# A change to a kernel

A Trainium2 kernel in raw Bass. Each change is traced through the code before it is run; then its result is given, and at the end why.

## The inputs

From the reference program:

~~~python
kernel_name = 'mk_adj_preln_d4_adj_256_5be0ea'
~~~

The reference program's inputs, by name, type and shape:

~~~text
x: float32 [4096, 256]
adj: int32 [4096, 4096]
L0_gnn_W: float32 [256, 256]
L0_gnn_a: float32 [4, 128]
L1_gnn_W: float32 [256, 256]
L1_gnn_a: float32 [512, 1]
L2_gnn_weights: float32 [4, 256, 64]
L2_gnn_biases: float32 [4, 64]
L2_gnn_phis: float32 [4, 128, 1]
L3_gnn_Wq: float32 [256, 256]
L3_gnn_bq: float32 [256]
L3_gnn_Wk: float32 [256, 256]
L3_gnn_bk: float32 [256]
L3_gnn_Wv: float32 [256, 256]
L3_gnn_bv: float32 [256]
~~~

## The kernel

This version passes the check below. Parts that the changes do not touch are left out, as marked.

~~~python
import concourse.bass as bass
from concourse import mybir
from contextlib import ExitStack
F32 = mybir.dt.float32
BF16 = mybir.dt.bfloat16
FP8 = mybir.dt.float8e4
I32 = mybir.dt.int32
I16 = mybir.dt.int16
ALU = mybir.AluOpType
ACT = mybir.ActivationFunctionType
AX = mybir.AxisListType.X
P = 128
N = 4096
D = 256
T = N // P
SLOTS = 24
KT = 10
EC = KT * P
FW = 1296
EPS = 1e-5
SEG = -1e38
# ... lines 22 to 27 stand in the diff
class Layer:
    def __init__(self, n, heads, slope, big):
        self.n, self.heads, self.slope, self.big = n, heads, slope, big
        self.hd = D // heads
        self.cols = 2 * D if n == 3 else D + heads
        self.row = D + heads + SLOTS // 2 if n == 0 else self.cols
LAYERS = [Layer(0, 4, 0.2, 1e30), Layer(1, 1, 0.01, 9e15), Layer(2, 4, 0.2, 1e9), Layer(3, 4, None, None)]
class Sem:
    def __init__(self, handle):
        self.h, self.n = handle, 0
class Queues:
    def __init__(self):
        self.q = {e: [] for e in ENGINES}
    def put(self, eng, fn, *waits, sem=None, by=1):
        self.q[eng].append((fn, waits, sem, by))
        if sem is not None:
            sem.n += by
            return sem, sem.n
    def emit(self, eng, e, i=None, per=None):
        seen = {}
        for fn, waits, sem, by in self.q[eng]:
# ... lines 49 to 60 left out
            if sem is not None:
                ins.then_inc(sem.h, by)
def wide(ap, axis, n):
    a = ap.unsqueeze(axis)
    shape = list(a.shape)
    shape[axis] = n
    return a.to_broadcast(shape)
def last_of(*instructions):
    return instructions[-1]
class Dense:
    def __init__(self, nc, ctx, io, sems):
        self.nc, self.io, self.sems = nc, io, sems
        self.phases = []
        sb = lambda n, s, d=F32: ctx.enter_context(nc.sbuf_tensor("d_" + n, s, d))
# ... lines 75 to 80 left out
        self.cols = sb("cols", [P, N])
        self.v = sb("v", [P, T, D])
        self.kt = sb("kt", [P, 2, N])
        self.ident = sb("ident", [P, P])
        self.one = sb("one", [1, P])
        self.rowid = sb("rowid", [P, 1])
        self.wx = sb("wx", [P, 2, 3 * D])
        self.bx = sb("bx", [1, 3 * D])
# ... lines 89 to 91 left out
        self.hT = sb("hT", [P, 2, P])
        self.pr = sb("pr", [P, 3 * D])
        self.qT = sb("qT", [P, 2, P])
        self.y = sb("y", [P, D])
        self.st = sb("st", [P, 16])
        self.s = sb("s", [P, 4])
        self.xd = [io["x"]] + [dr(f"x{n}", [N, D]) for n in range(1, 4)] + [io["out"]]
        self.vd, self.hd = dr("vd", [N, D]), dr("hd", [N, D])
# ... lines 100 to 102 left out
    def begin(self):
        self.Q, self.at, self.before = Queues(), None, {s: s.n for s in self.sems.values()}
    def step(self, eng, fn, dma=False):
        self.at = self.Q.put(eng, fn, self.at, sem=self.sems["dma" if dma else eng], by=16 if dma else 1)
    def end(self, n):
        per = {s: s.n - self.before[s] for s in self.before}
# ... lines 109 to 115 left out
        for Q, n, per, final in self.phases:
# ... lines 117 to 125 left out
    def load(self, out, src):
        self.step("scalar", lambda e, i=None: e.dma_start(out, src(i) if callable(src) else src,
                                                       allow_slow_non_contiguous=True), dma=True)
    def store(self, dst, src):
        self.step("scalar", lambda e, i=None: e.dma_start(dst(i) if callable(dst) else dst, src,
                                                       allow_slow_non_contiguous=True), dma=True)
    def rows(self, dram):
        return lambda i: dram[bass.ds(i * P, P), :]
    def weights(self, L):
        io, wx, ab, bx = self.io, self.wx, self.ab, self.bx
        H, hd = L.heads, L.hd
        load_weights(L, io, wx, ab, bx, self.load)
        if L.n == 3:
            return
        for s in (1, 0):
            dst = D + (H if s == 0 else 0)
            self.step("vector", lambda e, i=None, s=s: e.tensor_tensor(
                self.c16[:, 0:2 * D].rearrange("p (k n) -> p k n", k=2), wx[:, :, 0:D],
                wide(ab[:, s, :], 1, 2), ALU.mult))
            self.step("vector", lambda e, i=None, dst=dst: e.tensor_reduce(
                wx[:, :, dst:dst + H], self.c16[:, 0:2 * D].rearrange("p (k h d) -> p k h d", k=2, h=H), AX, ALU.add))
            if L.n == 2:
                self.step("vector", lambda e, i=None, s=s: e.tensor_tensor(
                    self.c16[0:1, 0:D], bx[0:1, 0:D], ab[0:1, s, :], ALU.mult))
                self.step("vector", lambda e, i=None, dst=dst: e.tensor_reduce(
                    bx[0:1, dst:dst + H], self.c16[0:1, 0:D].rearrange("p (h d) -> p h d", h=H), AX, ALU.add))
    def prologue(self, L, ps):
        st, x, h, pr = self.st, self.x, self.h, self.pr
        H = L.heads
# ... lines 155 to 166 left out
        cols = 3 * D if L.n == 3 else D + 2 * H
# ... lines 168 to 193 left out
    def attend(self, L, ps):
        H, hd = L.heads, L.hd
        c16, a16, mk, st, y, x = self.c16, self.a16, self.mk, self.st, self.y, self.x
# ... lines 197 to 202 left out
        V = lambda fn: self.step("vector", fn)
# ... lines 204 to 274 left out
        for L in LAYERS:
# ... lines 276 to 301 left out
class Sparse:
    def __init__(self, nc, ctx, io, ps):
        self.nc, self.io, self.ps = nc, io, ps
        self.Q = Queues()
        sem = lambda n: Sem(ctx.enter_context(nc.semaphore("s_" + n)))
        self.sv, self.ss, self.sp, self.sg = sem("v"), sem("s"), sem("p"), sem("g")
        self.s_adj = [sem(f"adj{n}") for n in range(3)]
        self.s_x = [sem(f"x{n}") for n in range(8)]
        self.s_w = sem("w")
        self.s_lst, self.s_sym = sem("lst"), sem("sym")
        self.s_flag = sem("flag")
        self.s_seg = sem("seg")
        self.s_d0 = [sem("d00"), sem("d01")]
        self.s_tab = [sem("tab0"), sem("tab1")]
        self.s_qst = [sem("qs0"), sem("qs1")]
        self.s_qld = [sem("ql0"), sem("ql1")]
        self.s_gat = [sem("gat0"), sem("gat1")]
        self.s_out = sem("out")
        dr = lambda n, s, d=F32: nc.dram_tensor("s_" + n, s, d).ap()
        self.flag_d, self.sym_d = dr("flag", [1, 1], I32), dr("sym", [1, 1], I32)
        self.seg_d = dr("segments", [T, FW], BF16)
        self.tab_d = [dr(f"tab{L.n}", [N, L.row]) for L in LAYERS]
        self.q_d = dr("q", [N, 3 * D], BF16)
# ... lines 325 to 331 stand in the diff
        self.lst = ji[:].rearrange("p (t s) -> p t s", t=T)
        self.irel, self.idx = (ji[:, T * KT * n:T * KT * (n + 1)].rearrange("p (t k) -> p t k", t=T) for n in range(2))
        self.idx = self.idx.bitcast(I32)
        self.wx, self.bx = sb("wx", [P, 2, 3 * D + 8]), sb("bx", [1, 3 * D + 8])
        self.tb = sb("tb", [P, 4 * 264])
        self.hb = sb("hb", [P, 2, D])
        self.hT = sb("hT", [P, 2, 2, P])
        self.stat = sb("stat", [P, 64])
        self.si = [sb(f"si{n}", [P, T, 4], BF16) for n in range(3)]
        self.sr = sb("sr", [P, 16])
        self.tmp = sb("tmp", [P, 2, 512])
        self.qs = sb("qs", [P, 2, 3 * D], BF16)
        with ExitStack() as own:
            s2 = lambda n, s, d=F32: sb(n, s, d, own)
            self.adj, self.ks = s2("adj", [P, 3, N], I32), s2("ks", [P, 2, N], I32)
            self.key, self.junk = s2("key", [P, N], I32), s2("junk", [P, N], mybir.dt.uint8)
            self.deg = s2("deg", [P, T])
            early = self.qs[:].rearrange("p b n -> p (b n)").bitcast(F32)
            self.cand = early[:, 0:256].rearrange("p (c n) -> p c n", c=2)
            self.cand2 = early[:, 256:384]
            self.lst16 = early[:, 0:T * SLOTS // 2]
            self.met = self.qs[:].rearrange("p b n -> p (b n)")[:, 0:40 * SLOTS]
# ... lines 354 to 369 stand in the diff
            self.sc, self.sc2 = s2("sc", [P, 160]), s2("sc2", [P, 192])
            self.y = s2("y", [P, D])
            self.em = s2("em", [P, D])
            self.rc = s2("rc", [P, 2, 4])
            self.own, self.hit = s2("own", [P, 2, 40]), s2("hit", [P, 40])
            self.missed = s2("missed", [P, 16])
            self.qr = s2("qr", [P, D])
    def V(self, fn, *w):
        return self.Q.put("vector", fn, *w, (self.sv, self.sv.n - 1), sem=self.sv)
    def S_(self, fn, *w):
        return self.Q.put("scalar", fn, *w, (self.ss, self.ss.n - 1), sem=self.ss)
    def PE(self, fn, *w):
# ... lines 382 to 389 stand in the diff
        ident, ones, iota1 = self.ident, self.ones, self.iota1
        a = self.G(lambda e: e.memset(ident[:], 0.0))
        self.t_ident = self.G(lambda e: e.affine_select(
            out=ident[:], in_=ident[:], compare_op=ALU.not_equal, fill=1.0, base=0, pattern=[[-1, P]],
            channel_multiplier=1), a)
        self.t_ones = self.G(lambda e: e.memset(ones[:], 1.0))
# ... lines 396 to 401 stand in the diff
                                     self.io["x"].rearrange("(t p) d -> p t d", p=P)[:, 4 * g:4 * g + 4, :]))
    def weights(self, L, *free):
        wx, bx, tmp = self.wx, self.bx, self.tmp
        ab = tmp[:, 0, :].rearrange("p (s n) -> p s n", s=2)
        prod = tmp[:, 1, :].rearrange("p (k n) -> p k n", k=2)
        H = L.heads
        w = []
        load_weights(L, self.io, wx, ab, bx, lambda out, src: w.append(self.dma(self.s_w, out, src, *free)))
        t = w[-1]
        if L.n != 3:
            for s in (1, 0):
                dst = D + (H if s == 0 else 0)
                a = self.V(lambda e, s=s: e.tensor_tensor(prod, wx[:, :, 0:D], wide(ab[:, s, :], 1, 2), ALU.mult), t)
                t = self.V(lambda e, dst=dst: e.tensor_reduce(
                    wx[:, :, dst:dst + H], prod.rearrange("p k (h d) -> p k h d", h=H), AX, ALU.add), a)
                if L.n == 2:
                    a = self.V(lambda e, s=s: e.tensor_tensor(prod[0:1, 0, :], bx[0:1, 0:D], ab[0:1, s, :], ALU.mult), t)
                    t = self.V(lambda e, dst=dst: e.tensor_reduce(
                        bx[0:1, dst:dst + H], prod[0:1, 0, :].rearrange("p (h d) -> p h d", h=H), AX, ALU.add), a)
        self.t_w = t
    def find(self, filler):
        adj, ks, key = self.adj, self.ks, self.key
# ... lines 424 to 453 left out
        for _ in chain:
            pass
        self.t_deg = dg
    def bound(self, loads):
        wx, bx, io = self.wx, self.bx, self.io
# ... lines 459 to 464 left out
        V, S_ = self.V, self.S_
# ... lines 466 to 488 left out
    def decide(self):
        lst, deg, sm, ps = self.lst, self.deg, self.small, self.ps
        a = self.V(lambda e: e.tensor_copy(self.lst16.bitcast(I16).rearrange("p (t s) -> p t s", t=T), lst), self.t_lst)
        self.t_lst16 = self.dma(self.s_lst, self.tab_d[0].rearrange("(t p) d -> p t d", p=P)[:, :, D + 4:D + 4 + SLOTS // 2],
                                self.lst16.rearrange("p (t s) -> p t s", t=T), a)
# ... lines 494 to 499 left out
        V = self.V
# ... lines 501 to 511 left out
        d = V(lambda e: e.tensor_tensor(sm[:, 3, :], sm[:, 3, :], sm[:, 2, :], ALU.add), d, b)
        d = V(lambda e: e.reduce_sum(self.stat[:, 63:64], sm[:, 3, :], AX), d)
        d = V(lambda e: e.tensor_tensor(self.stat[0:1, 63:64], self.stat[0:1, 63:64], self.stat[0:1, 61:62], ALU.add),
              d, self.t_bound)
        p = self.PE(lambda e: e.matmul(self.bank(0, 64, 1)[0:1, :], self.stat[:, 63:64], self.ones[:, 0:1], start=True,
                                       stop=True), d, self.t_off)
        self.flag = self.adj[0:1, 1, 0:1]
        f = V(lambda e: e.tensor_scalar(self.flag, self.bank(0, 64, 1)[0:1, :], float(3 * N + 1), None, ALU.is_equal), p)
        self.t_flag = self.dma(self.s_flag, self.flag_d, self.flag, f)
# ... lines 521 to 527 stand in the diff
            e.iota(self.i24[:], [[1, SLOTS]], base=0, channel_multiplier=0, allow_small_or_imprecise_dtypes=True),
            e.iota(rl[:, :, 25:26], [[0, T]], base=1, channel_multiplier=1, allow_small_or_imprecise_dtypes=True)))
        self.t_own = self.G(lambda e: e.iota(self.own[:, 0, :].rearrange("p (t k) -> p t k", t=4), [[P, 4], [0, KT]], base=0,
                                             channel_multiplier=0, allow_small_or_imprecise_dtypes=True), self.t_flag)
        t_end = V(lambda e: e.tensor_tensor(sm[:, 6, :], sm[:, 5, :], self.deg[:], ALU.add), self.t_off)
        t_beg = V(lambda e: e.tensor_scalar(sm[:, 7, :], sm[:, 5, :], -1.0, 0.5, ALU.mult, ALU.add), t_end)
        V(lambda e: e.tensor_copy(rl[:, :, 0:SLOTS], lst[:]), t_c)
        a = V(lambda e: e.tensor_copy(rl[:, :, 24:25], sm[:, 5, :].unsqueeze(2)))
        a = V(lambda e: e.tensor_copy(rh[0][:], rl[:]), a)
# ... lines 537 to 548 stand in the diff
                t = 4 * g + j
                def rows(e, t=t, j=j, h=h):
                    for k in range(KT):
                        for s in range(2):
                            m = e.matmul(self.bank(4 * h + j, 26 * k, 26), ST[:, t, P * k:P * k + P], rh[s][:, t, :],
                                         start=(s == 0), stop=(s == 1))
                    return m
                pe = self.PE(rows, st[t], t_rh, used[h])
            B = ps[:, 2048 * h:2048 * h + 2048].rearrange("p (j n) -> p j n", j=4)[:, :, 0:260].rearrange(
                "p j (k s) -> p j k s", k=KT)
            kk4 = self.kk[:].rearrange("p (j k) -> p j k", j=4)
            eq4 = self.eq[:].rearrange("p (j k) s -> p j k s", j=4)
            a = V(lambda e, B=B, kk4=kk4: e.tensor_tensor(kk4, wide(self.eix[:], 1, 4), B[:, :, :, 24], ALU.subtract), pe)
            b = V(lambda e, B=B, g=g: e.tensor_copy(self.irel[:, 4 * g:4 * g + 4, :], B[:, :, :, 25]))
            a = V(lambda e: e.tensor_tensor(self.eq[:], wide(self.i24[:], 1, 40), wide(self.kk[:], 2, SLOTS),
                                            ALU.is_equal), a)
            a = V(lambda e, B=B, eq4=eq4: e.tensor_tensor(eq4, eq4, B[:, :, :, 0:24], ALU.mult), a)
            used[h] = a
# ... lines 567 to 586 stand in the diff
        H = L.heads
        cols = D + 2 * H
        mv = st[:, 24:32].rearrange("p (j s) -> p j s", j=4)
        f = self.free
        for j in range(m):
            a = V(lambda e, j=j: e.bn_stats(st[:, 6 * j:6 * j + 6], xs[:, q0 + j, :]), *w, f.get("mv"))
            if j % 2:
                yield
        for j in range(m):
            a2 = V(lambda e, j=j: e.bn_aggr(mv[:, j, :], st[:, 6 * j:6 * j + 6]), a)
        yield
        a = V(lambda e: e.tensor_scalar(st[:, 32:32 + m], mv[:, 0:m, 1], EPS, None, ALU.add), a2)
        a = S_(lambda e: e.activation(st[:, 36:36 + m], st[:, 32:32 + m], ACT.Sqrt), a)
        yield
        a = V(lambda e: e.reciprocal(st[:, 40:40 + m], st[:, 36:36 + m]), a)
        yield
        a = V(lambda e: e.scalar_tensor_tensor(st[:, 44:44 + m], mv[:, 0:m, 0], -1.0, st[:, 40:40 + m], ALU.mult, ALU.mult), a,
              f.get("nmr"))
# ... lines 605 to 677 stand in the diff
        a = V(lambda e: e.tensor_copy(si[0][:, sl, 0:H], src), s1, *[f.get("si")])
        yield
        a = V(lambda e: e.tensor_tensor(r, src, si[0][:, sl, 0:H], ALU.subtract), a)
        yield
        a = V(lambda e: e.tensor_copy(si[1][:, sl, 0:H], r), a)
        yield
        a = V(lambda e: e.tensor_tensor(si[2][:, sl, 0:H], r, si[1][:, sl, 0:H], ALU.subtract), a)
        f["tb"] = d
        f["tbv"] = a
        self.t_si = a
        self.t_tab = [d]
        yield
    def gather(self, L, n, t0, G):
        b = n % 2
        W = L.row
        gb = self.gb[:, b, :]
        first = n < 2
        for c in range(G * KT):
            t, k = t0 + c // KT, c % KT
            last = self.free.get(("gb", b, c // KT)) if k == 0 else None
# ... lines 698 to 704 stand in the diff
                         wide(self.seg_d[t0:t0 + G, 512 * half:512 * half + HW], 1, H), self.t_seg,
                         self.free.get(f"d0{b}"))
        return tok, d
    def scores(self, L, n, t0, G, tok):
        V, S_, PE, ps = self.V, self.S_, self.PE, self.ps
        b, H = n % 2, L.heads
        GH = G * H
        f = self.free
        got, d0t = tok
        W = L.row
        g4 = self.gb[:, b, 0:G * KT * W].rearrange("p (t k w) -> p t k w", t=G, k=KT)
# ... lines 716 to 719 left out
        pv = g4[:, :, :, pcol].rearrange("p t k h -> p k t h")
        if L.n == 3:
            for t in range(G):
                for c in range(5):
                    bk = (0, 6)[c % 2]
                    def expand(e, t=t, c=c, bk=bk):
                        for i in range(2):
                            k = 2 * c + i
                            for s in range(3):
# ... lines 729 to 740 stand in the diff
                    yield
                self.query(t0 + t + 2, pe)
            for s in range(2):
                c = S_(lambda e, s=s: e.activation(twice[:, :, s, :], raw[:, 4 * s:4 * s + HC, :], ACT.Copy), a,
# ... lines 745 to 751 stand in the diff
                        o = k * GH + t * H
                        for s in range(3):
# ... lines 754 to 764 stand in the diff
                                                            raw[:, 4 * s:4 * s + HC, :], ALU.mult, ALU.max), a,
                      f.get("twice"))
            f["sc"] = a
        pc = ps[0:2 * GH, 1024:1024 + HE]
        def turn(e):
# ... lines 770 to 776 stand in the diff
        a = V(lambda e: e.tensor_tensor_scan(F, d0[:, 0:HE], pc, SEG, ALU.add, ALU.max), pe, d0t, f.get("F"))
        yield
        a = V(lambda e: e.tensor_tensor_scan(F[:, ::-1], d0[:, HE:0:-1], F[:, ::-1], SEG, ALU.add, ALU.max), a)
# ... lines 780 to 803 stand in the diff
        V = self.V
        m = KT * G
        g16 = self.gb[:, n % 2, 0:m * LAYERS[0].row].bitcast(I16).rearrange("p (c w) -> p c w", c=m)
        theirs = g16[:, :, 2 * (D + 4):2 * (D + 4) + SLOTS]
        met = self.met[:, 0:m * SLOTS].rearrange("p (c s) -> p c s", c=m)
        irel = self.irel[:, t0:t0 + G, :].rearrange("p t k -> p (t k)")
        own, hit = self.own[:, 1, 0:m], self.hit[:, 0:m]
        a = V(lambda e: e.scalar_tensor_tensor(own, irel, float(P * t0), self.own[:, 0, 0:m], ALU.add, ALU.add),
              self.t_own)
        a = V(lambda e: e.tensor_tensor(met, theirs, wide(own, 2, SLOTS), ALU.is_equal), a, got, self.t_lst16)
        yield
        self.t_met = V(lambda e: e.tensor_reduce(hit, met, AX, ALU.add), a)
        a = V(lambda e: e.scalar_tensor_tensor(hit, hit, -1.0, irel, ALU.add, ALU.mult), self.t_met)
        yield
# ... lines 818 to 829 stand in the diff
            self.t_ql[t] = self.dma(self.s_qld[t % 2], self.qs[:, t % 2, :], self.q_d[P * t:P * t + P, :], free,
                                    *self.t_tab3)
    def combine(self, L, n, t0, G):
        V, S_, PE, ps, xs = self.V, self.S_, self.PE, self.ps, self.xs
        b, H, hd = n % 2, L.heads, L.hd
        f = self.free
        W = L.row
        g4 = self.gb[:, b, 0:G * KT * W].rearrange("p (t k w) -> p t k w", t=G, k=KT)
        lo, v0 = (D - 4, D) if L.n == 3 else (0, 0)
        p0 = D - 4 if L.n == 3 else D
        width = 260 if L.n == 3 else D + H
        def out(t):
# ... lines 842 to 878 stand in the diff
            x = xs[:, tt, :]
            y3 = self.y[:].rearrange("p (h d) -> p h d", h=H)
            rc = self.rc[:, tt % 2, :]
# ... lines 882 to 892 stand in the diff
                    a = V(lambda e: e.scalar_tensor_tensor(x, self.y[:], 0.0, x, ALU.max, ALU.add), a)
                    yield
                    a = V(lambda e: e.scalar_tensor_tensor(x, self.em[:], -1.0, x, ALU.add, ALU.add), ex, a)
                else:
                    a = V(lambda e: e.tensor_tensor(x, x, self.y[:], ALU.add), a)
            if L.n == 3:
                self.t_out = self.dma(self.s_out, self.io["out"][P * tt:P * tt + P, :], x, a)
# ... lines 900 to 910 stand in the diff
        for s in sizes:
            groups.append((t0, s))
            t0 += s
        nxt = LAYERS[L.n + 1] if L.n < 3 else None
        self.t_si_all = self.t_si
        if L.n == 3:
            self.t_tab3 = list(self.t_tab)
            self.t_ql = {}
# ... lines 919 to 925 stand in the diff
            for _ in self.scores(L, n, t0, G, tok[n]):
                next(side, None)
                next(side, None)
            if L.n == 0:
                for _ in self.mutual(n, t0, G, tok[n][0]):
                    next(side, None)
            for _ in self.combine(L, n, t0, G):
                next(side, None)
            for _ in side:
                pass
            if n + 2 < len(groups):
                tok.append(self.gather(L, n + 2, *groups[n + 2]))
            if nxt:
                side = self.tables(nxt, t0, G, (self.t_x_new,))
        if L.n == 0:
            self.symmetric(len(groups))
# ... lines 942 to 948 stand in the diff
            for g in range(8):
                for n, _ in enumerate(self.tables(LAYERS[0], 4 * g, 4, (self.t_x[g],))):
                    if n % 6 == 5:
                        yield
        pace = tables()
        self.find(pace)
        for _ in pace:
            pass
        self.decide()
    def run(self):
        self.edges()
        for L in LAYERS[:2]:
            self.layer(L)
    def rest(self):
        for L in LAYERS[2:]:
            self.layer(L)
        self.Q.put("sync", lambda e: e.nop(), self.t_out)
def program(nc, x, adj, W0, a0, W1, a1, weights, biases, phis, Wq, bq, Wk, bk, Wv, bv, out):
    io = dict(x=x, adj=adj, W0=W0, a0=a0, W1=W1, a1=a1, weights=weights, biases=biases, phis=phis,
              Wq=Wq, bq=bq, Wk=Wk, bk=bk, Wv=Wv, bv=bv, out=out)
    with ExitStack() as ctx:
        ps = ctx.enter_context(nc.psum_tensor("ps", [P, 4096], F32))
        banks = [ps[:, 512 * n:512 * n + 512] for n in range(8)]
        sems = {n: Sem(ctx.enter_context(nc.semaphore("g_" + n))) for n in ENGINES + ("dma",)}
# ... lines 973 to 977 left out
        head, s.Q = s.Q, Queues()
# ... lines 979 to 982 left out
        middle, s.Q = s.Q, Queues()
# ... lines 984 to 986 left out
        def choose(name, e, flag, sem, at, sparse):
            e.wait_ge(sem.h, 16)
# ... lines 989 to 1001 left out
        def _(e):
            both_paths("sync", e)
        @block.gpsimd
        def _(e):
            both_paths("gpsimd", e)
        @block.scalar
        def _(e):
            both_paths("scalar", e)
        @block.vector
        def _(e):
            both_paths("vector", e)
        @block.tensor
        def _(e):
# ... lines 1015 to 1017 left out
def kernel(**inputs):
# ... lines 1019 to 1024 left out
    for name in _INS:
        a = _np.ascontiguousarray(inputs[name])
        arrays[f"in_{name}_dram"] = a
        args.append(nc.dram_tensor(f"in_{name}_dram", a.shape, _mybir.dt.from_np(a.dtype), kind="ExternalInput").ap())
    args.append(nc.dram_tensor("out_0_dram", (4096, 256), _mybir.dt.float32, kind="ExternalOutput").ap())
# ... lines 1030 to 1032 left out
~~~

## The check

Each version is built for the chip and then run in the instruction-level simulator with its race detector on. The run must end, and the outputs must be finite and agree with the reference within bounds. A version can fail by a data race, a semaphore race, a deadlock, NaN or inf, wrong values, a read of memory that it has not written, or a refusal by the build. The simulator fills memory that was never written with NaN and refuses most reads of bytes that still belong to an earlier tile. The race detector takes semaphore waits and drains, with what follows from them, as order. Queue order serves between TensorE's matmuls and transposes, except in the row-tile case below; on another engine it does not order a compute instruction's write after an earlier compute instruction's read, whatever the distance. It also counts as data races, when nothing orders them, two engines on one PSUM bank and 32-partition quadrant, reads included; two matmuls from different row tiles of one tiling mode into one bank and quadrant; and two Pool instructions in which different Q7 cores both read or both write the same 16 partitions, the cores being counted from each operand's start partition. A wait on an engine's compute instruction covers its earlier compute instructions. Most reads of SBUF or PSUM bytes last written under another tensor's name are refused, padding included.

## Change 1, to the kernel above

~~~diff
--- before.py
+++ after.py
@@ -22,6 +22,7 @@
 HC = 6
 HE = HC * P
 HW = HE + 8
+EARLY = 60
 GW = D + 8
 REACH = 4900.0
 ENGINES = ("sync", "gpsimd", "scalar", "vector", "tensor")
@@ -325,7 +326,7 @@
         def sb(n, s, d=F32, c=ctx):
             return c.enter_context(nc.sbuf_tensor("s_" + n, s, d))
         self.ident, self.iota1 = sb("ident", [P, P]), sb("iota1", [P, P])
-        self.ones = sb("ones", [P, P])
+        self.ones, self.ident8 = sb("ones", [P, P]), sb("ident8", [P, P], FP8)
         self.xs = sb("xs", [P, T, D])
         self.ST = sb("ST", [P, T, EC], FP8)
         ji = sb("ji", [P, T * SLOTS])
@@ -354,16 +355,20 @@
             self.small = early[:, 480:736].rearrange("p (s t) -> p s t", s=8)
         with ExitStack() as own:
             s2 = lambda n, s, d=F32: sb(n, s, d, own)
-            self.iotaE, self.sgn = s2("iotaE", [P, EC]), s2("sgn", [P, 2, EC], BF16)
-            self.rl = s2("rl", [P, T, 26])
+            s2("early", [P, EARLY * LAYERS[0].row])
             self.rh = [s2("rh0", [P, T, 26], BF16), s2("rh1", [P, T, 26], BF16)]
-            self.eq, self.kk, self.jv = s2("eq", [P, 40, 24]), s2("kk", [P, 40]), s2("jv", [P, 40])
+            self.kk, self.jv = s2("kk", [P, 40]), s2("jv", [P, 40])
             self.eix, self.i24 = s2("eix", [P, KT]), s2("i24", [P, SLOTS])
-            self.irt, self.seg, self.segb = s2("irt", [T, EC]), s2("seg", [T, FW]), s2("segb", [T, FW], BF16)
+            u = s2("u", [P, 2 * EC + T * 26 + 40 * 24 + 16])
+            self.iotaE = u[:, 0:EC]
+            self.sgn = u[:, EC:2 * EC].bitcast(BF16).rearrange("p (b n) -> p b n", b=2)
+            self.rl = u[:, 2 * EC:2 * EC + T * 26].rearrange("p (t s) -> p t s", t=T)
+            self.eq = u[:, 2 * EC + T * 26:2 * EC + T * 26 + 960].rearrange("p (c s) -> p c s", c=40)
+            self.irt, self.seg, self.segb = u[0:T, 0:EC], u[0:T, EC:EC + FW], u[0:T, EC + FW:EC + FW + FW // 2].bitcast(BF16)
         with ExitStack() as own:
             s2 = lambda n, s, d=F32: sb(n, s, d, own)
             self.gb = s2("gb", [P, 2, 40 * 272])
-            self.S = s2("S", [P, 2, 5, P])
+            self.S = s2("S", [P, 2, 4, P])
             self.F = s2("F", [32, HE])
             self.d0 = s2("d0", [32, 2, HW], BF16)
             self.pw = s2("pw", [P, 40])
@@ -382,8 +387,8 @@
         return self.Q.put("tensor", fn, *w, sem=self.sp)
     def G(self, fn, *w):
         return self.Q.put("gpsimd", fn, *w, sem=self.sg)
-    def dma(self, sem, out, src, *w):
-        return self.Q.put("sync", lambda e: e.dma_start(out, src, allow_slow_non_contiguous=True), *w, sem=sem, by=16)
+    def dma(self, sem, out, src, *w, eng="sync"):
+        return self.Q.put(eng, lambda e: e.dma_start(out, src, allow_slow_non_contiguous=True), *w, sem=sem, by=16)
     def bank(self, b, a=0, n=512):
         return self.ps[:, 512 * b + a:512 * b + a + n]
     def constants(self):
@@ -396,6 +401,7 @@
         self.t_iota1 = self.G(lambda e: e.iota(iota1[:], [[1, P]], base=1, channel_multiplier=0,
                                                allow_small_or_imprecise_dtypes=True))
         self.t_key = self.G(lambda e: e.iota(self.key[:], [[1, N]], base=1, channel_multiplier=0))
+        self.G(lambda e: e.tensor_scalar(self.ident8[:], ident[:], 1.0, None, ALU.mult, saturate=False), self.t_ident)
         self.t_x = []
         for g in range(8):
             self.t_x.append(self.dma(self.s_x[g], self.xs[:, 4 * g:4 * g + 4, :],
@@ -521,7 +527,7 @@
     def edges(self, filler=None):
         sm, lst, rl, rh, ST = self.small, self.lst, self.rl, self.rh, self.ST
         V, ps = self.V, self.ps
-        t_e = self.G(lambda e: e.iota(self.iotaE[:], [[1, EC]], base=0, channel_multiplier=0,
+        t_e = self.G(lambda e: e.iota(self.iotaE, [[1, EC]], base=0, channel_multiplier=0,
                                       allow_small_or_imprecise_dtypes=True), self.t_flag)
         t_c = self.G(lambda e: last_of(
             e.iota(self.eix[:], [[P, KT]], base=0, channel_multiplier=1, allow_small_or_imprecise_dtypes=True),
@@ -537,12 +543,13 @@
         t_rh = V(lambda e: e.tensor_tensor(rh[1][:], rl[:], rh[0][:], ALU.subtract), a)
         st, tok = [], []
         for t in range(T):
-            g = self.S_(lambda e, t=t: e.activation(self.sgn[:, t % 2, :], self.iotaE[:], ACT.Sign,
+            g = self.S_(lambda e, t=t: e.activation(self.sgn[:, t % 2, :], self.iotaE, ACT.Sign,
                                                     bias=sm[:, 7, t:t + 1]), t_e, t_beg, st[t - 2] if t > 1 else None)
-            st.append(V(lambda e, t=t: e.scalar_tensor_tensor(ST[:, t, :], self.iotaE[:], sm[:, 6, t:t + 1],
+            st.append(V(lambda e, t=t: e.scalar_tensor_tensor(ST[:, t, :], self.iotaE, sm[:, 6, t:t + 1],
                                                               self.sgn[:, t % 2, :], ALU.is_lt, ALU.is_equal,
                                                               saturate=False), g))
         used = [None, None]
+        self.t_idx = []
         for g in range(8):
             h = g % 2
             for j in range(4):
@@ -567,20 +574,21 @@
             a = V(lambda e: e.tensor_reduce(self.jv[:], self.eq[:], AX, ALU.add), a)
             t_idx = V(lambda e, g=g: e.tensor_scalar(self.idx[:, 4 * g:4 * g + 4, :].rearrange("p t k -> p (t k)"),
                                                      self.jv[:], -1.0, 0.0, ALU.add, ALU.max), a)
-        self.t_idx = t_idx
+            self.t_idx.append(t_idx)
         def back(e):
             for k in range(KT):
                 m = e.transpose(ps[0:T, P * k:P * k + P], self.irel[:, :, k], self.ident[:])
             return m
         p = self.PE(back, b, self.t_ident, *used)
-        z = V(lambda e: e.memset(self.seg[:], SEG), t_idx)
-        a = c = V(lambda e: e.tensor_copy(self.irt[:], ps[0:T, 0:EC]), p)
+        z = V(lambda e: e.memset(self.seg, SEG), t_idx)
+        a = c = V(lambda e: e.tensor_copy(self.irt, ps[0:T, 0:EC]), p)
         a = V(lambda e: e.tensor_tensor(self.seg[:, 1:EC], self.irt[:, 1:EC], self.irt[:, 0:EC - 1], ALU.not_equal), a, z)
         a = V(lambda e: e.tensor_scalar(self.seg[:, 1:EC], self.seg[:, 1:EC], SEG, None, ALU.mult), a)
-        a = V(lambda e: e.tensor_copy(self.segb[:], self.seg[:]), a)
-        self.t_seg = self.dma(self.s_seg, self.seg_d, self.segb[:], a)
-        for b in ("sx", "pc", "pt", "o4", "o5"):
-            self.free[b] = c
+        a = V(lambda e: e.tensor_copy(self.segb, self.seg[:]), a)
+        self.t_seg = self.dma(self.s_seg, self.seg_d, self.segb, a)
+        for b in range(8):
+            self.free["bank", b] = c
+        self.t_scratch = c = self.t_seg
     def tables(self, L, q0, m, w=()):
         V, S_, PE, ps, st = self.V, self.S_, self.PE, self.ps, self.stat
         xs, tb, hb, hT, wx = self.xs, self.tb, self.hb, self.hT, self.wx
@@ -605,73 +613,85 @@
         yield
         tbq = tb[:].rearrange("p (j n) -> p j n", j=4)
         qs = self.qs
-        for j in range(m):
+        def turned(j):
             t = q0 + j
             b = t % 2
             h = tbq[:, j, 0:D] if L.n == 1 else hb[:, b, :]
-            hd = S_(lambda e, h=h, t=t, j=j: e.activation(h, xs[:, t, :], ACT.Relu, bias=st[:, 44 + j:45 + j],
-                                                        scale=st[:, 40 + j:41 + j]), a,
-                    f.get("tb") if L.n == 1 else f.get(f"hb{b}"))
+            hd = S_(lambda e: e.activation(h, xs[:, t, :], ACT.Relu, bias=st[:, 44 + j:45 + j], scale=st[:, 40 + j:41 + j]),
+                    a, f.get("tb") if L.n == 1 else f.get(f"hb{b}"))
             f["nmr"] = hd
-            tr = PE(lambda e, h=h: last_of(*[e.transpose(self.bank(6, P * k, P), h[:, P * k:P * k + P], self.ident[:])
-                                             for k in range(2)]), hd, f.get("hTps"), self.t_ident)
+            tr = PE(lambda e: last_of(*[e.transpose(self.bank(6, P * k, P), h[:, P * k:P * k + P], self.ident[:])
+                                        for k in range(2)]), hd, f.get(("bank", 6)), self.t_ident)
             f[f"hb{b}"] = tr
             yield
-            cp = S_(lambda e, b=b: e.activation(hT[:, b, :, :].rearrange("p k m -> p (k m)"), self.bank(6, 0, D),
-                                                ACT.Copy), tr, f.get(f"hT{b}"))
-            f["hTps"] = cp
-            yield
+            cp = S_(lambda e: e.activation(hT[:, b, :, :].rearrange("p k m -> p (k m)"), self.bank(6, 0, D), ACT.Copy),
+                    tr, f.get(f"hT{b}"))
+            f["bank", 6] = cp
+            yield hd, cp
+        def projected(j, hd, cp):
+            t = q0 + j
+            b = t % 2
+            def proj(out, a, c, bias):
+                def run(e):
+                    for k in range(2):
+                        x = e.matmul(out, hT[:, b, k, :], wx[:, k, a:c], start=(k == 0), stop=(k == 1 and not bias))
+                    if bias:
+                        x = e.matmul(out, self.ones[0:1, :], self.bx[0:1, a:c], start=False, stop=True)
+                    return x
+                return run
             if L.n == 3:
-                def kv(e, b=b):
-                    for c in range(2):
-                        e.matmul(self.bank(6, D, D), hT[:, b, c, :], wx[:, c, 0:D], start=(c == 0), stop=False)
-                    e.matmul(self.bank(6, D, D), self.ones[0:1, :], self.bx[0:1, 0:D], start=False, stop=True)
-                    for c in range(2):
-                        e.matmul(self.bank(7), hT[:, b, c, :], wx[:, c, D:3 * D], start=(c == 0), stop=False)
-                    return e.matmul(self.bank(7), self.ones[0:1, :], self.bx[0:1, D:3 * D], start=False, stop=True)
-                pr = PE(kv, cp, self.t_w, f.get("pr"), self.t_ones)
-                f[f"hT{b}"] = pr
+                kv, qp = self.bank(7), self.bank(0, 0, D)
+                pk = PE(proj(kv, D, 3 * D, True), cp, self.t_w, f.get(("bank", 7)), self.t_ones)
+                pq = PE(proj(qp, 0, D, True), f.get(("bank", 0)))
+                f[f"hT{b}"] = f["wx"] = pq
                 yield
                 kvt = tb[:, 512 * b:512 * b + 512]
-                s1 = S_(lambda e, kvt=kvt: e.activation(kvt, self.bank(7), ACT.Copy), pr, f.get(f"kv{b}"))
-                f[f"kv{b}"] = self.dma(self.s_tab[b], self.tab_d[3][P * t:P * t + P, :], kvt, s1)
-                q, qp = qs[:, b, :], self.bank(6, D, D)
-                s2 = S_(lambda e, q=q, qp=qp: e.activation(q[:, 0:D], qp, ACT.Copy, scale=0.125), pr, f.get(f"qs{b}"))
+                s1 = S_(lambda e: e.activation(kvt, kv, ACT.Copy), pk, f.get(f"kv{b}"))
+                f["bank", 7] = s1
+                f[f"kv{b}"] = self.dma(self.s_tab[b], self.tab_d[3][P * t:P * t + P, :], kvt, s1, eng="scalar")
+                q = qs[:, b, :]
+                s2 = S_(lambda e: e.activation(q[:, 0:D], qp, ACT.Copy, scale=0.125), pq, f.get(f"qs{b}"))
                 yield
-                r = V(lambda e, q=q, qp=qp: e.scalar_tensor_tensor(self.qr[:], qp, 0.125, q[:, 0:D], ALU.mult, ALU.subtract),
+                r = V(lambda e: e.scalar_tensor_tensor(self.qr[:], qp, 0.125, q[:, 0:D], ALU.mult, ALU.subtract),
                       s2, f.get("qr"))
-                f["pr"] = f["hTps"] = r
+                f["bank", 0] = r
                 yield
-                s3 = S_(lambda e, q=q: e.activation(q[:, D:2 * D], self.qr[:], ACT.Copy), r)
+                s3 = S_(lambda e: e.activation(q[:, D:2 * D], self.qr[:], ACT.Copy), r)
                 yield
-                r = V(lambda e, q=q: e.tensor_tensor(q[:, 2 * D:3 * D], self.qr[:], q[:, D:2 * D], ALU.subtract), s3)
+                r = V(lambda e: e.tensor_tensor(q[:, 2 * D:3 * D], self.qr[:], q[:, D:2 * D], ALU.subtract), s3)
                 f["qr"] = r
                 f[f"qs{b}"] = self.dma(self.s_qst[b], self.q_d[P * t:P * t + P, :], q, r)
                 yield
-                continue
-            def proj(e, b=b):
-                for c in range(2):
-                    m = e.matmul(self.bank(7, 0, cols), hT[:, b, c, :], wx[:, c, 0:cols], start=(c == 0),
-                                 stop=(c == 1 and L.n < 2))
-                if L.n == 2:
-                    m = e.matmul(self.bank(7, 0, cols), self.ones[0:1, :], self.bx[0:1, 0:cols], start=False, stop=True)
-                return m
-            pr = PE(proj, cp, self.t_w, f.get("pr"), self.t_ones)
-            f[f"hT{b}"] = pr
+                return
+            pr = PE(proj(self.bank(7, 0, cols), 0, cols, L.n == 2), cp, self.t_w, f.get(("bank", 7)), self.t_ones)
+            f[f"hT{b}"] = f["wx"] = pr
             yield
             if L.n == 1:
-                v = V(lambda e, t=t: e.tensor_tensor(xs[:, t, :], xs[:, t, :], self.bank(7, 0, D), ALU.add), pr, hd)
-                s1 = S_(lambda e, j=j: e.activation(tbq[:, j, D:D + 2], self.bank(7, D, 2), ACT.Copy), v, f.get("tb"))
-                f["pr"] = s1
+                v = V(lambda e: e.tensor_tensor(xs[:, t, :], xs[:, t, :], self.bank(7, 0, D), ALU.add), pr, hd)
+                s1 = S_(lambda e: e.activation(tbq[:, j, D:D + 2], self.bank(7, D, 2), ACT.Copy), v, f.get("tb"))
             else:
-                s1 = S_(lambda e, j=j: e.activation(tbq[:, j, 0:cols], self.bank(7, 0, cols), ACT.Copy), pr, f.get("tb"))
-                f["pr"] = s1
+                s1 = S_(lambda e: e.activation(tbq[:, j, 0:cols], self.bank(7, 0, cols), ACT.Copy), pr, f.get("tb"))
+            f["bank", 7] = self.t_s1 = s1
             yield
+        def steps(g):
+            for x in g:
+                if x is None:
+                    yield
+                else:
+                    done.append(x)
+                    yield
+        done = []
+        yield from steps(turned(0))
+        for j in range(m):
+            if j + 1 < m:
+                yield from steps(turned(j + 1))
+            yield from projected(j, *done[j])
+        s1 = self.t_s1
         if L.n == 3:
             self.t_tab = [f["kv0"], f["kv1"], f["qs0"], f["qs1"]]
             return
         d = self.dma(self.s_tab[0], self.tab_d[L.n].rearrange("(t p) d -> p t d", p=P)[:, q0:q0 + m, 0:D + H],
-                     tbq[:, 0:m, 0:D + H], s1)
+                     tbq[:, 0:m, 0:D + H], s1, eng="scalar")
         sl = slice(q0, q0 + m)
         src = tbq[:, 0:m, D + H:D + 2 * H]
         si, r = self.si, self.sr[:, 0:m * H].rearrange("p (j h) -> p j h", j=m)
@@ -698,7 +718,8 @@
             tok = self.Q.put("gpsimd", lambda e, c=c, t=t, k=k: e.indirect_dma_start(
                 gb[:, W * c:W * c + W], None, self.tab_d[L.n],
                 bass.IndirectOffsetOnAxis(ap=self.idx[:, t, k:k + 1], axis=0)),
-                *(self.t_tab if first else ()), self.t_idx, self.t_seg, last, sem=self.s_gat[b], by=16)
+                *(self.t_tab if first else ()), self.t_lst16, self.t_idx[t // 4],
+                self.t_seg if L.n == 0 and b * 40 + c >= EARLY else None, last, sem=self.s_gat[b], by=16)
         H = L.heads
         for half in range(2):
             d = self.dma(self.s_d0[b], self.d0[half * G * H:(half + 1) * G * H, b, :],
@@ -729,12 +750,12 @@
                                 m = e.matmul(self.bank(bk, D * i, D), self.ST[:, t0 + t, P * k:P * k + P],
                                              self.qs[:, (t0 + t) % 2, D * s:D * s + D], start=(s == 0), stop=(s == 2))
                         return m
-                    pe = PE(expand, self.t_ql[t0 + t], f.get(f"qx{bk}"))
+                    pe = PE(expand, self.t_ql[t0 + t], f.get(("bank", bk)))
                     pr = self.tmp[:, (t0 + t + c) % 2, :].rearrange("p (k d) -> p k d", k=2)
                     v = V(lambda e, t=t, c=c, bk=bk, pr=pr: e.tensor_tensor(
                         pr, self.bank(bk).rearrange("p (k d) -> p k d", k=2), g4[:, t, 2 * c:2 * c + 2, 0:D], ALU.mult),
                         pe, got)
-                    f[f"qx{bk}"] = v
+                    f["bank", bk] = v
                     a = V(lambda e, t=t, c=c, pr=pr: e.tensor_reduce(
                         sc[:, 2 * c:2 * c + 2, t, :], pr.rearrange("p k (h d) -> p k h d", h=4), AX, ALU.add), v,
                         f.get("sc"))
@@ -745,7 +766,7 @@
                        f.get("twice"))
             f["sc"] = a = c
         else:
-            sx = self.bank(0, 0, KT * GH)
+            sx = self.bank(3, 0, KT * GH)
             def expand(e):
                 for t in range(G):
                     for k in range(KT):
@@ -754,11 +775,11 @@
                             m = e.matmul(sx[:, o:o + H], self.ST[:, t0 + t, P * k:P * k + P],
                                          self.si[s][:, t0 + t, 0:H], start=(s == 0), stop=(s == 2))
                 return m
-            pe = PE(expand, self.t_si_all, f.get("sx"))
+            pe = PE(expand, self.t_si_all, f.get(("bank", 2)))
             f["si"] = pe
             a = V(lambda e: e.tensor_tensor(sc, sx.rearrange("p (k t h) -> p k t h", k=KT, t=G), pv, ALU.add), pe, got,
                   f.get("sc"))
-            f["sx"] = a
+            f["bank", 2] = a
             yield
             for s in range(2):
                 a = V(lambda e, s=s: e.scalar_tensor_tensor(twice[:, :, s, :], raw[:, 4 * s:4 * s + HC, :], L.slope,
@@ -770,7 +791,7 @@
             for k in range(HC):
                 x = e.transpose(pc[:, P * k:P * k + P], twice[:, k, :, :].rearrange("p s n -> p (s n)"), self.ident[:])
             return x
-        pe = PE(turn, a, f.get("pc"))
+        pe = PE(turn, a, f.get(("bank", 2)))
         f["twice"] = pe
         yield
         F, d0 = self.F[0:2 * GH, :], self.d0[0:2 * GH, b, :]
@@ -780,24 +801,23 @@
         f[f"d0{b}"] = a
         yield
         a = V(lambda e: e.tensor_tensor(F, pc, F, ALU.subtract), a)
-        f["pc"] = a
-        yield
-        pt = self.bank(7 if L.n == 3 else 1, 0, HC * 2 * GH)
+        yield
+        pt = self.bank(2, 0, HC * 2 * GH)
         def turn_back(e):
             for k in range(HC):
                 x = e.transpose(pt[:, 2 * k * GH:2 * (k + 1) * GH], F[:, P * k:P * k + P], self.ident[0:2 * GH, 0:2 * GH])
             return x
-        pe = PE(turn_back, a, f.get("pt"))
+        pe = PE(turn_back, a)
         f["F"] = pe
         yield
         pd = pv
         if L.n == 1:
-            V(lambda e: e.memset(pv, 1.0))
+            self.t_sum = V(lambda e: e.memset(pv, 1.0))
             pd = self.pw[:, 0:KT * G].rearrange("p (k t h) -> p k t h", k=KT, t=G)
         pt5 = pt.rearrange("p (k s t h) -> p k s t h", k=HC, s=2, t=G)
         for s in range(2):
             for t in range(G):
-                self.t_p = f["pt"] = S_(lambda e, s=s, t=t: e.activation(
+                self.t_p = f["bank", 2] = S_(lambda e, s=s, t=t: e.activation(
                     pd[:, 5 * s:5 * s + 5, t, :], pt5[:, s:s + 5, s, t, :], ACT.Exp), pe, f.get("pw"))
         yield
     def mutual(self, n, t0, G, got):
@@ -818,12 +838,12 @@
         self.t_missed = V(lambda e: e.reduce_sum(self.missed[:, n:n + 1], hit, AX), a)
         yield
     def symmetric(self, groups):
-        missed, o = self.missed, self.bank(0, 0, 1)[0:1, :]
+        missed, o = self.missed, self.bank(2, 0, 1)[0:1, :]
         a = self.V(lambda e: e.reduce_sum(missed[:, 15:16], missed[:, 0:groups], AX), self.t_missed)
         p = self.PE(lambda e: e.matmul(o, missed[:, 15:16], self.ones[:, 0:1], start=True, stop=True), a,
-                    self.free["sx"])
+                    self.free["bank", 2])
         sym = missed[0:1, 14:15].bitcast(I32)
-        self.free["sx"] = v = self.V(lambda e: e.tensor_scalar(sym, o, 0.0, None, ALU.is_equal), p)
+        self.free["bank", 2] = v = self.V(lambda e: e.tensor_scalar(sym, o, 0.0, None, ALU.is_equal), p)
         self.t_sym = self.dma(self.s_sym, self.sym_d, sym, v)
     def query(self, t, free=None):
         if t < T:
@@ -842,37 +862,48 @@
             ob = 4 + (t0 + t) % 2
             o = self.bank(ob, 0, width)
             return (ob, o, o[:, 4:260], o[:, 0:4]) if L.n == 3 else (ob, o, o[:, 0:D], o[:, D:D + H])
+        ks = 4 if L.n == 3 else 0
+        banks = {0: (0, 1), 1: (0, 1), 2: (1,), 3: (1, 7)}[L.n]
         def weigh(t):
-            tt = t0 + t
-            ob, o, _, _ = out(t)
-            m = None
             if L.n != 1:
                 vv = g4[:, t, :, v0:v0 + D].rearrange("p k (h d) -> p k h d", h=H)
-                m = V(lambda e: e.tensor_tensor(vv, vv, wide(g4[:, t, :, p0:p0 + H], 3, hd), ALU.mult), self.t_p)
-            for half in range(2):
-                for i in range(5):
-                    k = 5 * half + i
-                    irel = self.irel[:, tt, k:k + 1]
-                    if L.n == 1:
-                        s = V(lambda e, half=half, i=i, irel=irel, k=k: e.tensor_scalar(
-                            self.S[:, half, i, :], self.iota1[:], irel, self.pw[:, k * G + t:k * G + t + 1], ALU.is_equal, ALU.mult),
-                            f.get(f"S{half}"), self.t_p)
-                    else:
-                        s = V(lambda e, half=half, i=i, irel=irel: e.tensor_scalar(
-                            self.S[:, half, i, :], self.iota1[:], irel, None, ALU.is_equal),
-                            f.get(f"S{half}"), self.t_iota1)
-                def agg(e, half=half):
-                    for i in range(5):
-                        k = 5 * half + i
-                        x = e.matmul(o, self.S[:, half, i, :], g4[:, t, k, lo:lo + width], start=(k == 0),
-                                     stop=(k == KT - 1))
-                    return x
-                pe = PE(agg, m, s, f.get(f"o{ob}"))
-                f[f"S{half}"] = pe
-                yield
-            f["gb", b, t] = pe
-            f["pw"] = s
-            self.t_agg[t] = pe
+                m = [S_(lambda e, k=k, h=h: e.activation(vv[:, k, h, :], vv[:, k, h, :], ACT.Copy,
+                                                         scale=g4[:, t, k, p0 + h:p0 + h + 1]), self.t_p)
+                     for k in range(ks) for h in range(H)][-1:] if ks else []
+                m.append(V(lambda e: e.tensor_tensor(vv[:, ks:], vv[:, ks:], wide(g4[:, t, ks:, p0:p0 + H], 3, hd),
+                                                     ALU.mult), self.t_p))
+                return m
+            return [self.t_sum]
+        def stage(t, u, z, bk):
+            n = min(4, KT - 4 * u)
+            def turn(e):
+                for i in range(n):
+                    k = 4 * u + i
+                    x = e.matmul(self.bank(bk, P * i, P), self.ST[:, t0 + t, P * k:P * k + P], self.ident8[:],
+                                 start=True, stop=True)
+                return x
+            pe = PE(turn, f.get(("bank", bk)))
+            if L.n == 1:
+                for i in range(n):
+                    o = (4 * u + i) * G + t
+                    s = S_(lambda e, i=i, o=o: e.activation(self.S[:, z, i, :], self.bank(bk, P * i, P), ACT.Copy,
+                                                            scale=self.pw[:, o:o + 1]), pe, self.t_p, f.get(f"S{z}"))
+                f["pw"] = s
+            else:
+                s = S_(lambda e: e.activation(self.S[:, z, 0:n, :].rearrange("p i n -> p (i n)"), self.bank(bk, 0, P * n),
+                                              ACT.Copy), pe, f.get(f"S{z}"))
+            f["bank", bk] = s
+            return s
+        def add(t, u, z, s, m):
+            ob, o, _, _ = out(t)
+            def agg(e):
+                for i in range(min(4, KT - 4 * u)):
+                    k = 4 * u + i
+                    x = e.matmul(o, self.S[:, z, i, :], g4[:, t, k, lo:lo + width], start=(k == 0), stop=(k == KT - 1))
+                return x
+            f[f"S{z}"] = pe = PE(agg, *m, s, f.get(("bank", ob)) if u == 0 else None)
+            if u == 2:
+                f["gb", b, t] = self.t_agg[t] = pe
         def finish(t):
             tt = t0 + t
             ob, o, ov, op = out(t)
@@ -882,11 +913,11 @@
             r = V(lambda e: e.reciprocal(rc[:, 0:H], op), self.t_agg[t])
             if L.n == 1:
                 a = V(lambda e: e.scalar_tensor_tensor(x, ov, rc[:, 0:1], x, ALU.mult, ALU.add), r)
-                f[f"o{ob}"] = a
+                f["bank", ob] = a
             else:
                 a = V(lambda e: e.tensor_tensor(y3, ov.rearrange("p (h d) -> p h d", h=H),
                                                 wide(rc[:, 0:H], 2, hd), ALU.mult), r)
-                f[f"o{ob}"] = a
+                f["bank", ob] = a
                 if L.n == 0:
                     c = V(lambda e: e.tensor_scalar(self.em[:], self.y[:], 0.0, None, ALU.min), a)
                     ex = S_(lambda e: e.activation(self.em[:], self.em[:], ACT.Exp), c)
@@ -900,11 +931,21 @@
             self.t_x_new = a
             yield
         self.t_agg = {}
-        yield from weigh(0)
+        before = None
         for t in range(G):
-            if t + 1 < G:
-                yield from weigh(t + 1)
-            yield from finish(t)
+            m = weigh(t)
+            for u in range(3):
+                z, bk = self.staged % 2, banks[self.staged % len(banks)]
+                self.staged += 1
+                now = (t, u, z, stage(t, u, z, bk), m)
+                if before:
+                    add(*before)
+                before = now
+                yield
+            if t:
+                yield from finish(t - 1)
+        add(*before)
+        yield from finish(G - 1)
     def layer(self, L):
         sizes = [2] * 16 if L.n == 3 else [4] * 7 + [2, 2]
         groups, t0 = [], 0
@@ -919,7 +960,7 @@
             self.query(0)
             self.query(1)
         if nxt:
-            self.weights(nxt, self.free["pr"])
+            self.weights(nxt, self.free["wx"])
         tok = [self.gather(L, n, *groups[n]) for n in range(2)]
         side = iter(())
         for n, (t0, G) in enumerate(groups):
@@ -942,7 +983,7 @@
         for _ in side:
             pass
     def look(self):
-        self.free = {}
+        self.free, self.t_s1, self.staged = {}, None, 0
         self.constants()
         self.weights(LAYERS[0])
         def tables():
~~~

### Trace

1. The diff in order.
- `EARLY = 60`; `ident8` [P,P] FP8 in the long-lived scope.
- Second scope: an `early` spacer, one `u` holding views `iotaE`, `sgn`, `rl`, `eq`, and overlaid `irt`, `seg`, `segb`. Third scope: `S` shrinks to [P,2,4,P].
- `dma` gains `eng`; table stores move to the scalar queue. Pool writes `ident8`.
- `edges`: `t_idx` becomes a list of eight; `free["bank", 0..7]` replaces the named PSUM keys.
- `tables`: `turned`/`projected` are pipelined; the layer 3 query goes to bank 0.
- `gather`: waits `t_lst16`, `t_idx[t // 4]`, and `t_seg` only from slot 60 of layer 0.
- `scores`/`symmetric`: `sx` in bank 3, `pt` in bank 2, one key `("bank", 2)`.
- `combine`: S comes from PE products of `ST` with `ident8`, copied by ScalarE; `weigh` splits work in layer 3.
- `layer`/`look`: key `"wx"`, `t_s1`, `staged`.

2. Do early gathers overwrite live scratch? Layer 0 row is 256+4+12 = 272 words. `early` takes 60*272*4 = 65280 bytes, and `gb` starts at the same scope base. Slot index is `b * 40 + c`: group 0 uses 0..39, group 1 uses 40..79. Slot 59 ends at byte 65280 exactly; slot 60 waits `t_seg`. Scratch after that: `rh` 3328, `kk`/`jv` 320, `eix`/`i24` about 160, `u` 4368*4 = 17472, ending near 86560, below the 87040 bytes of `gb`. Thus no scratch lies beneath `S` or `F`. The first scope's `adj`, `ks` and `key` lie there too, but Pool's first edge iota waits `self.t_flag`, a DMA behind the deciding chain, and gathers follow it on Pool and wait on the vector chain. Closed.

3. First scope: 49152+32768+16384+4096 puts `deg` at 102400..102528. Third scope now: 87040, S 4096, F 3072, d0 3104, pw 160, sc 640, sc2 768, y and em 2048, rc 32, own 320, hit 160, missed 64, ending at 101504; `qr` takes 101504..102528 and so now touches `deg`. `deg` is last read by `t_end` in `edges`; `qr` is first written by layer 3 tables. `own` sits at 100960, in `junk`, behind `t_flag`. The region shrinks by 1024 bytes while `ident8` adds 128, so space does not tighten.

4. Aliases in `u`: `iotaE` 0..1280, `sgn` 1280..2560, `rl` 2560..3392, `eq` 3392..4352. `irt` covers 0..1280, `seg` 1280..2576, `segb` 2576..3224. `seg` is memset after `t_idx`; the vector `st` reads of `sgn` precede it, and those waited for the ScalarE `g`. `irt` is written after `p`, which follows those same reads. `rl` is last read when `rh[1]` is made. Each `V` call also waits `self.sv.n - 1`, which covers every earlier `V` call but the one just before it, so with the explicit waits the writes after reads here are ordered by semaphore. `seg` is fully set by the memset. All bytes carry the name `u`.

5. Who orders `ident8` before `stage`? `stage` waits only `f.get(("bank", bk))`. Pool writes it before `t_e`; ScalarE waits `t_e`, the vector `st` waits ScalarE, and PE waited `st[t]` in `edges`. A wait covers earlier Pool instructions, so the order holds. Values: `out[e, j] = ST[j, e]`, one where row j owns edge e, which equals `iota1[j] == irel[e]`; empty edges give zero rows. 0 and 1 are exact in FP8.

6. `S` and output banks. `staged` 0: z=0; 1: z=1, then `add` 0; 2: z=0, waiting `f["S0"]` from `add` 0. So reuse is guarded. Chunks are 4, 4, 2. For t, `add(t,0)` waits the bank `ob` key from `finish(t-2)`, which was emitted at the end of trip t-1. The last trip ends with `add(*before)` before `finish(G - 1)`. `start` is true only at k=0, `stop` at k=9, and bank 4 or 5 serves no other group meanwhile. Stage products each use `start=True` in one bank, but none accumulates; PSUM rules in the Trainium skill say that only bits, not data, are cleared.

7. Is every `agg` operand ready? Layers 0 and 2: `m` is the vector product, behind `t_p`. Layer 3: ks=4, ScalarE scales k 0..3, VectorE 4..9, and `m` holds both. Layer 1: `m` is `t_sum`, behind the vector add that waited `got`. `pw` is now read only by ScalarE, and the next Exp that writes it waits `f.get("pw")`. The next gather waits the u==2 `add`, hence all earlier readers, `mutual` included through the vector product.

8. PSUM keys. `pc` is 1024..1792, banks 2 and half of 3; `sx` is in bank 3; `pt` in bank 2. The next `expand` waits the last Exp, which follows the subtract from `pc`. `turn_back` waits that subtract. Staging: layers 0 and 1 use 0,1; layer 2 uses 1 while layer 3 tables use 0,6,7; layer 3 uses 1,7 with scores in 0,6. In `projected`, VectorE's read of bank 0 waits `s2`, so the two readers do not collide. All go through `("bank", n)`; after `edges` all eight keys hold the `irt` copy.

9. Pipelined tables. `turned(0)`, then `turned(1)`, `projected(0)`, `turned(2)`, `projected(1)`. `hT[0]` for trip 2 waits the matmul of trip 0; bank 6 waits the preceding copy. Helpers take j as an argument, so no late binding. `done[j]` is filled before use. `f["wx"]` is the last matmul that reads the weights, itself behind `t_w`, so the previous `weights` call is done with `tmp` as well.

10. Scalar-queue stores wait `s1` and count on `s_tab`. Within a layer the next write of `tb` waits `f["tb"]` or `f["kv{b}"]`, so two of its stores are not open on one count. The Trainium skill on DMA says that only the full count means all data landed; the gathers wait for that full count. `t_lst16` is awaited separately for its twelve table columns.

11. Legality: Copy with a [P,1] fp32 scale fits ScalarE's stated scale operand; Pool touches only SBUF. `bound` and `find` interiors are left out, so any old key there is not visible.

12. No fault follows from the printed lines. The riskiest new access is the early gather into `gb`, closed by the 65280-byte boundary with `t_flag` ahead and `t_seg` from slot 60. A pass is forecast, with residual doubt in operand checks and the left-out lines.

Verdict before the run: it passes the check (chance of passing: 78 in 100).

### Result

The version passed the check.

## Why change 1 passed

A near version failed with a data race:

~~~text
RaceCondition: Single-core race (core 0)
READ(s_tab0) without proper synchronization with prior op WRITE(s_tab0) that updates s_lst to 16, but this READ only waited on s_lst >= 0. Both are SDMA packets (numbered per (queue, engine) ring, over the whole run, in the order their producers registered them): prior is packets on HWDGE queue of SP (qSPDynamicHW) engines 0,1,2,3,4,5,6,7,8,9,10,11,12,13,14,15 (#47 on engine 0); current is packet #0 on SWDGE queue 0 (qPoolDynamic) engine 0: different DMA queues, and nothing but a waited semaphore orders packets across queues. Remedy: wait the earlier DMA's semaphore before issuing the later on [cut]
[cut]
~~~

From that version to this one:

~~~diff
--- before.py
+++ after.py
@@ -719,5 +719,5 @@
                 gb[:, W * c:W * c + W], None, self.tab_d[L.n],
                 bass.IndirectOffsetOnAxis(ap=self.idx[:, t, k:k + 1], axis=0)),
-                *(self.t_tab if first else ()), self.t_idx[t // 4],
+                *(self.t_tab if first else ()), self.t_lst16, self.t_idx[t // 4],
                 self.t_seg if L.n == 0 and b * 40 + c >= EARLY else None, last, sem=self.s_gat[b], by=16)
         H = L.heads
@@ -813,5 +813,5 @@
         pd = pv
         if L.n == 1:
-            V(lambda e: e.memset(pv, 1.0))
+            self.t_sum = V(lambda e: e.memset(pv, 1.0))
             pd = self.pw[:, 0:KT * G].rearrange("p (k t h) -> p k t h", k=KT, t=G)
         pt5 = pt.rearrange("p (k s t h) -> p k s t h", k=HC, s=2, t=G)
@@ -874,5 +874,5 @@
                                                      ALU.mult), self.t_p))
                 return m
-            return []
+            return [self.t_sum]
         def stage(t, u, z, bk):
             n = min(4, KT - 4 * u)
~~~

The weakest place is the early gather. `decide` stores the neighbour lists from `self.lst16` into the extra columns of `tab_d[0]`, on the sync queue with `s_lst`. Layer 0 gathers then read whole rows of `L.row` words from that DRAM table, on Pool's queue. The rule, from the message and from the Trainium skill's DMA page, is that only a waited completion semaphore orders DMAs on different queues.

Before the change every gather waited `self.t_seg`. That store is issued on sync after the `lst16` store, but the DMA page says completion is not FIFO per issuing engine. The same page says that a semaphore increment lands only after every earlier write from its SDMA engine, so a full `t_seg` count can cover the `lst16` store where its DMA runs on all of that store's engines. The printed lines do not settle what gave the order before the change. After the change, slots below `EARLY` have no `t_seg` wait, and `self.t_idx[t // 4]` says nothing of the store.

The near version lacked `self.t_lst16` there, and its message names the pair: a write of `s_tab0` that raises `s_lst` to 16, and a Pool-queue read that waited only on `s_lst >= 0`. The added `self.t_lst16` closes it.

The near version also returned `[]` where this one returns `[self.t_sum]`, so no printed wait tied layer 1's first `agg` matmuls to `memset(pv, 1.0)`. Its message does not reach that pair; that it would race is likely, not run.

On a chip. No chip run of this version is shown, and a pass in the simulator leaves that open.

The trace in hindsight. The forecast was right. Step 10 decided it, briefly: "`t_lst16` is awaited separately for its twelve table columns" (`SLOTS // 2` = 12, correct). Step 7 closed the second risk with `t_sum`. Step 12 ranked the SBUF boundary as riskiest, whereas the near run broke on the DRAM table.

Step 2's "Thus no scratch lies beneath `S` or `F`" rests on its sizes; recounted, 65280 + 3328 + 320 + 160 + 17472 = 86560, below 87040, so it stands. Step 3's 101504 and 102528 also recount.

Step 8's "layer 3 tables use 0,6,7" is true; the code confirms those banks. 

Steps 2, 3 and 11 leaned on left-out lines of `find`, `bound` and `decide`, which also binds `deg`; the pass settles those doubts for the simulator.

To carry over. When a change lets a DMA read start before a late wait it used to have, list every DMA write into the same DRAM tensor, side columns included, and check that each one is still covered by a wait: on its own completion semaphore, or on the full count of a later DMA of the same queue that runs on all of that write's engines.
